# A change to a kernel

A Trainium2 kernel in Tile for eight cores. Each change is traced through the code before it is run; then its result is given, and at the end why.

## The inputs

From the reference program:

~~~python
kernel_name = 'mk_recurrent_d1_jaxref_r8_108117'
~~~

The reference program's inputs, by name, type and shape, before any split over the cores:

~~~text
L0_attn_x: bfloat16 [8, 512, 128]
L0_attn_Wq: bfloat16 [128, 128]
L0_attn_bq: bfloat16 [128]
L0_attn_Wdown: bfloat16 [128, 32]
L0_attn_bdown: bfloat16 [32]
L0_attn_Wup: bfloat16 [32, 256]
L0_attn_bup: bfloat16 [256]
L0_attn_Wout: bfloat16 [128, 128]
L0_attn_bout: bfloat16 [128]
L0_ffn_ln1_weight: bfloat16 [128]
L0_ffn_ln1_bias: bfloat16 [128]
L0_ffn_ln2_weight: bfloat16 [128]
L0_ffn_ln2_bias: bfloat16 [128]
L0_ffn_qkv_weight: bfloat16 [192, 128]
L0_ffn_proj_weight: bfloat16 [128, 128]
L0_ffn_router_weight: bfloat16 [128, 8]
L0_ffn_moe_w1: bfloat16 [8, 128, 256]
L0_ffn_moe_w2: bfloat16 [8, 256, 128]
~~~

## The kernel

This version passes the check below.

~~~python
import numpy as np
import ml_dtypes
from concourse import bass, mybir
from concourse import libnrt
BF = mybir.dt.bfloat16
F32 = mybir.dt.float32
HF = mybir.dt.float16
ACT = mybir.ActivationFunctionType
ALU = mybir.AluOpType
AX = mybir.AxisListType
EPS = 1e-05
CAP = 1280.0
NEG = -1.0e30
def input_shard_spec():
    return {"L0_attn_x": (None, ("core_a", "core_b", "hbm"), None)}
def _constants():
    p = np.arange(128)
    ident = np.eye(128, dtype=np.float32)
    same = p[:, None] // 32 == p[None, :] // 32
    strict = (same & (p[:, None] < p[None, :])).astype(np.float32)
    incl = (same & (p[:, None] <= p[None, :])).astype(np.float32)
    ind = np.zeros((128, 2, 8), np.float32)
    for sh in range(2):
        for s4 in range(4):
            ind[s4 * 32 : (s4 + 1) * 32, sh, sh * 4 + s4] = 1.0
    lo = np.zeros((4, 4, 8), np.float32)
    hi = np.zeros((4, 8, 8), np.float32)
    for s in range(4):
        lo[s, s + 1 :, :] = NEG
        hi[s, s + 5 :, :] = NEG
    mask = np.broadcast_to(np.concatenate([lo.reshape(-1), hi.reshape(-1)]), (128, 384))
    packed = np.concatenate([ident, strict, incl, ind.reshape(128, 16), mask], axis=1)
    pre = np.zeros((8, 64, 2, 128), np.float32)
    for c in range(8):
        for c2 in range(8):
            for s2 in range(8):
                for s in range(8):
                    if s2 < s or (s2 == s and c2 < c):
                        pre[c, c2 * 8 + s2, s // 4, (s % 4) * 32 : (s % 4 + 1) * 32] = 1.0
    return packed.astype(ml_dtypes.bfloat16), pre.reshape(8, 64, 256).astype(ml_dtypes.bfloat16)
def _routes(arm):
    rank = arm.logical % 8
    base = arm.logical - rank
    phys = [libnrt.logical_to_physical_core_id(base + r) for r in range(8)]
    masks = {r: libnrt.get_dma_mask_from_physical(phys[r], phys[0]) for r in range(1, 8)}
    return rank, libnrt.PhysicalAddress.from_phys(phys[0]), masks
def kernel(tc, ins, outs):
    nc = tc.nc
    out = outs[0]
    I = {k.replace("L0_", ""): v for k, v in ins.items()}
    packed_np, pre_np = _constants()
    packed_d = nc.inline_tensor(packed_np, name="packed_consts")
    pre_d = nc.inline_tensor(pre_np, name="prefix_masks")
    groups = [list(range(8))]
    isq = float(1.0 / np.sqrt(8.0))
    with (
        tc.sbuf_pool(name="sb", bufs=1) as sb,
        tc.psum_pool(name="psh", bufs=1) as psh,
        tc.psum_pool(name="psa", bufs=3) as psa,
        tc.psum_pool(name="psb", bufs=3) as psb,
    ):
        written_order = tc.manual_schedule(
            engines={mybir.EngineType.PE, mybir.EngineType.Activation, mybir.EngineType.DVE})
        written_order.__enter__()
        def T(shape, dt, name):
            return sb.tile(shape, dt, name=name)
        def A(shape, dt=F32):
            return psa.tile(shape, dt, tag="a", name="a")
        def B(shape, dt=F32):
            return psb.tile(shape, dt, tag="b", name="b")
        x = T([128, 4, 128], BF, "x")
        nc.sync.dma_start(
            out=x[:].rearrange("p (sh c) h -> p sh (c h)", sh=2),
            in_=I["attn_x"][:, :, :].rearrange("(sh s) (bh bl) h -> (s bh) sh (bl h)", sh=2, bl=2))
        cst = T([128, 784], BF, "cst")
        nc.scalar.dma_start(out=cst[:], in_=packed_d[:, :])
        ident = cst[:, 0:128]
        strict = cst[:, 128:256]
        incl = cst[:, 256:384]
        ind = cst[:, 384:400].rearrange("p (i s) -> p i s", i=2)
        mask_lo = cst[:, 400:528]
        mask_hi = cst[:, 528:784]
        wqkv = T([96, 2, 128], BF, "wqkv")
        nc.sync.dma_start(out=wqkv[:], in_=I["ffn_qkv_weight"][:, :].rearrange("(a o) h -> o a h", a=2))
        lnv = T([128, 4], BF, "lnv")
        for k, n in enumerate(["ffn_ln1_weight", "ffn_ln1_bias"]):
            nc.gpsimd.dma_start(out=lnv[:, k : k + 1], in_=I[n][:].unsqueeze(1))
        wdown = T([128, 32], BF, "wdown")
        nc.sync.dma_start(out=wdown[:], in_=I["attn_Wdown"][:, :])
        bdown = T([128, 1], BF, "bdown")
        nc.vector.memset(bdown[:], 1.0)
        nc.gpsimd.dma_start(out=bdown[0:32, :], in_=I["attn_bdown"][:].unsqueeze(1))
        wup = T([128, 256], BF, "wup")
        nc.gpsimd.memset(wup[:], 0.0)
        nc.sync.dma_start(out=wup[0:32, :], in_=I["attn_Wup"][:, :])
        nc.sync.dma_start(out=wup[32:33, :], in_=I["attn_bup"][:].unsqueeze(0))
        wq = T([128, 128], BF, "wq")
        nc.sync.dma_start(out=wq[:], in_=I["attn_Wq"][:, :])
        brow = T([128, 512], BF, "brow")
        nc.gpsimd.memset(brow[:], 0.0)
        nc.sync.dma_start(out=brow[0:1, 0:128], in_=I["attn_bq"][:].unsqueeze(0))
        wproj = T([128, 128], BF, "wproj")
        nc.sync.dma_start(out=wproj[:], in_=I["ffn_proj_weight"][:, :])
        w1 = T([128, 8, 256], BF, "w1")
        nc.sync.dma_start(out=w1[:], in_=I["ffn_moe_w1"][:, :, :].rearrange("e h f -> h e f"))
        w2 = T([128, 8, 2, 128], BF, "w2")
        nc.sync.dma_start(out=w2[:], in_=I["ffn_moe_w2"][:, :, :].rearrange("e (f a) h -> f e a h", a=2))
        wout = T([128, 128], BF, "wout")
        nc.sync.dma_start(out=wout[:], in_=I["attn_Wout"][:, :])
        bout = T([128, 128], BF, "bout")
        nc.sync.dma_start(out=bout[:], in_=I["attn_bout"][:].unsqueeze(0).to_broadcast([128, 128]))
        V, S, P, G = nc.vector, nc.scalar, nc.tensor, nc.gpsimd
        S.preload_act_table_set("natural_log_exp_and_others")
        wdT = T([128, 128], BF, "wdT")
        V.memset(wdT[:], 0.0)
        fill = T([128, 512], BF, "fill")
        V.memset(fill[:], 0.0)
        ones = T([128, 128], BF, "ones")
        V.memset(ones[:], 0.0)
        V.memset(ones[0:1, :], 1.0)
        eps1 = T([128, 2], F32, "eps1")
        V.memset(eps1[:, 0:1], EPS * EPS)
        V.memset(eps1[:, 1:2], EPS)
        idh = T([128, 128], HF, "idh")
        def warm(n, cols=512):
            warm_ps = B([128, cols])
            for _ in range(n):
                P.matmul(warm_ps[:], fill[:, 0:128], fill[:, 0:cols], start=True, stop=True)
        def mm(o, lhsT, rhs, start, stop):
            return P.matmul(o, lhsT, rhs, start=start, stop=stop, skip_group_check=True)
        def stats(src, n, name):
            st = T([128, n, 6], F32, name + "_st")
            mv = T([128, n, 2], F32, name + "_mv")
            for i in range(n):
                V.bn_stats(st[:, i, :], src[:, i, :])
            for i in range(n):
                V.bn_aggr(mv[:, i, :], st[:, i, :])
            return mv
        lnf = T([128, 4], F32, "lnf")
        xn = T([128, 4, 128], HF, "xn")
        xm = T([128, 4, 128], HF, "xm")
        lnT = T([128, 512], HF, "lnT")
        qk2 = T([128, 8, 128], HF, "qk2")
        v2 = T([128, 8, 8, 8], HF, "v2")
        xnT = T([128, 512], BF, "xnT")
        lv = T([128, 2, 4], F32, "lv")
        rs = T([128, 2, 4], F32, "rs")
        mvs = [stats(x[:, 2 * sh : 2 * sh + 2, :], 2, f"ln1{sh}") for sh in range(2)]
        warm(7)
        V.tensor_copy(lnf[:, 0:2], lnv[:, 0:2])
        tpd = B([32, 128], BF)
        P.transpose(tpd[:], wdown[:], ident)
        def root(v, sh, exp):
            t = slice(2 * sh, 2 * sh + 2)
            if exp:
                S.activation(rs[:, v, t], lv[:, v, t], ACT.Exp, scale=-0.5)
            elif v:
                S.activation(lv[:, 1, t], mvs[sh][:, :, 1], ACT.Ln, bias=eps1[:, 1:2])
            else:
                S.activation(lv[:, 0, t], mvs[sh][:, :, 1], ACT.Ln, bias=eps1[:, 0:1], scale=1.0 + EPS)
        root(0, 0, False)
        S.copy(idh[:], ident)
        root(0, 0, True)
        root(0, 1, False)
        root(1, 0, False)
        root(0, 1, True)
        root(1, 1, False)
        S.copy(wdT[0:32, :], tpd[:])
        S.activation(rs[:, 1, :], lv[:, 1, :], ACT.Exp, scale=-0.5)
        def normalise(eng, dst, v, i):
            eng.tensor_scalar(dst[:, i, :], x[:, i, :], mvs[i // 2][:, i % 2, 0:1], rs[:, v, i : i + 1],
                              op0=ALU.subtract, op1=ALU.mult)
        wt = T([128, 2, 192], BF, "wt")
        wtp = [A([128, 96], BF) for hh in range(2)]
        tv = [wtp[hh][:].rearrange("p (g c) -> p g c", g=2) for hh in range(2)]
        for hh in range(2):
            P.transpose(wtp[hh][:], wqkv[:, hh, :], ident[0:96, 0:96])
        lnT_ps = [A([128, 256], HF), B([128, 256], HF)]
        for i in range(4):
            normalise(V, xm, 0, i)
            P.transpose(lnT_ps[i // 2][:].rearrange("h (s bl bh) -> h bl s bh", s=4, bl=2)[:, i % 2], xm[:, i, :], idh[:])
        for hh in range(2):
            S.copy(wt[:, hh, 0:64].rearrange("p (g c) -> p g c", g=2), tv[hh][:, :, 0:32])
            S.copy(wt[:, hh, 64:128].rearrange("p (g q d) -> p g q d", g=2, q=4),
                   tv[hh][:, :, 32:40].unsqueeze(2).to_broadcast([128, 2, 4, 8]))
        for sh in range(2):
            S.activation(lnT[:, sh * 256 : (sh + 1) * 256], lnT_ps[sh][:], ACT.Identity,
                         bias=lnf[:, 1:2], scale=lnf[:, 0:1])
        pw = B([128, 2, 256])
        mm(pw[:, 0], wdT[:], wup[:], True, True)
        mm(pw[:, 1], bdown[:].to_broadcast([128, 128]), wup[:], True, True)
        for i in range(4):
            normalise(V, xn, 1, i)
        wpn = T([128, 2, 128], BF, "wpn")
        for j in range(2):
            G.tensor_copy(wpn[:, :, j * 64 : (j + 1) * 64].rearrange("p a (d c) -> p a d c", d=8),
                          wproj[:].rearrange("p (a c d) -> p a d c", a=2, c=8))
        wp = T([128, 2, 2, 128], BF, "wp")
        G.memset(wp[:], 0.0)
        for k, n in enumerate(["ffn_ln2_weight", "ffn_ln2_bias"]):
            nc.gpsimd.dma_start(out=lnv[:, k + 2 : k + 3], in_=I[n][:].unsqueeze(1))
        wr = T([128, 8], BF, "wr")
        nc.gpsimd.dma_start(out=wr[:], in_=I["ffn_router_weight"][:, :])
        pre = T([64, 2, 128], BF, "pre")
        pid = nc.gpsimd.partition_id()
        nc.gpsimd.dma_start(
            out=pre[:], in_=pre_d[bass.ds(pid, 1), :, :].rearrange("a k (i t) -> (a k) i t", i=2))
        G.tensor_copy(lnf[:, 2:4], lnv[:, 2:4])
        iota8 = T([128, 4, 2, 8], F32, "iota8")
        G.iota(iota8[:], pattern=[[0, 8], [1, 8]], base=0, channel_multiplier=0, allow_small_or_imprecise_dtypes=True)
        def qk_heads(sh):
            pq = A([128, 4, 128])
            for s in range(4):
                for hh in range(2):
                    mm(pq[hh * 64 : (hh + 1) * 64, s, :], lnT[:, (sh * 4 + s) * 64 : (sh * 4 + s + 1) * 64],
                       wt[:, hh, 0:128], True, True)
            return pq
        def qk_evac(sh, pq):
            S.copy(qk2[:, sh * 4 : sh * 4 + 4, :], pq[:])
        wkv = T([128, 256], BF, "wkv")
        def kv_weights(lo):
            for c, p, dst in ((0, 128, wkv[:, 0:256]), (1, 1, brow[0:1, 256:512])):
                pwv = pw[0:p, c].rearrange("p (g c) -> p g c", c=16)
                if lo:
                    S.copy(dst[:, 0:128].rearrange("p (g d) -> p g d", d=8), pwv[:, :, 0:8])
                else:
                    S.copy(dst[:, 128:256].rearrange("p (d g) -> p d g", d=8),
                           pwv[:, :, 8:16].rearrange("p g d -> p d g"))
        for hh in range(2):
            V.tensor_copy(wt[:, hh, 128:192].rearrange("p (d g q) -> p d g q", d=8, g=2),
                          tv[hh][:, :, 40:48].rearrange("p g d -> p d g").unsqueeze(3).to_broadcast([128, 8, 2, 4]))
        pq0 = qk_heads(0)
        qk_evac(0, pq0)
        tp = B([128, 512], HF)
        for i in range(4):
            P.transpose(tp[:, i * 128 : (i + 1) * 128], xn[:, i, :], idh[:])
        V.tensor_copy(xnT[:], tp[:])
        pq1 = qk_heads(1)
        kv_weights(True)
        qk_evac(1, pq1)
        def v_heads():
            pq = A([128, 8, 64])
            for s in range(8):
                for hh in range(2):
                    mm(pq[hh * 64 : (hh + 1) * 64, s, :], lnT[:, s * 64 : (s + 1) * 64], wt[:, hh, 128:192], True, True)
            return pq
        st = {}
        def products(sh):
            nt, mask = ((4, mask_lo), (8, mask_hi))[sh]
            pr = T([128, 4, nt, 64], HF, f"pr2_{sh}")
            V.tensor_tensor(
                pr[:], qk2[:, sh * 4 : sh * 4 + 4, 0:64].unsqueeze(2).to_broadcast([128, 4, nt, 64]),
                qk2[:, 0:nt, 64:128].unsqueeze(1).to_broadcast([128, 4, nt, 64]), op=ALU.mult)
            st[sh] = (nt, mask, pr)
        def pair_scores(sh, d0=0, d1=8):
            nt, mask, pr = st[sh][:3]
            if d0 == 0:
                sc = A([128, 4, nt, 8])
                st[sh] += (sc,)
                mm(sc[:].rearrange("p s t h -> p (s t h)"), ident, mask, True, False)
            sc = st[sh][3]
            scf = sc[:].rearrange("p s t h -> p (s t h)")
            for d in range(d0, d1):
                mm(scf, idh[:], pr[:].rearrange("p s t (h d) -> p (s t h) d", d=8)[:, :, d], False, d == 7)
            if d1 == 8:
                st[sh] = (nt, sc)
        def softmax(sh):
            nt, sc = st[sh]
            nm = T([128, 4, 8], BF, f"nm2_{sh}")
            V.tensor_reduce(nm[:], sc[:].rearrange("p s t h -> p s h t"), axis=AX.X, op=ALU.max, negate=True)
            mm(sc[:], ident, nm[:].unsqueeze(2).to_broadcast([128, 4, nt, 8]), False, True)
            e2 = T([128, 4, nt, 8], HF, f"e2_{sh}")
            S.activation(e2[:].rearrange("p s t h -> p (s t h)"), sc[:].rearrange("p s t h -> p (s t h)"),
                         ACT.Exp, scale=isq)
            st[sh] = (nt, e2)
        def denominator(sh):
            nt, e2 = st[sh]
            ao = A([128, 5, 64])
            zp = ao[:, 4, 0:32].rearrange("p (s h) -> p s h", h=8)
            for t in range(nt):
                mm(zp, idh[:], e2[:, :, t, :], t == 0, t == nt - 1)
            rz = T([128, 4, 8], F32, f"rz2_{sh}")
            S.activation(rz[:], zp, ACT.Ln)
            S.activation(rz[:], rz[:], ACT.Exp, scale=-1.0)
            st[sh] = (nt, e2, ao, rz)
        def values(sh, t0, t1):
            nt, e2, ao, rz = st[sh]
            for t in range(t0, t1):
                s0 = max(t - 4 * sh, 0)
                pv = T([128, 4 - s0, 8, 8], HF, f"pv{sh}_{t}")
                V.tensor_tensor(
                    pv[:], e2[:, s0:4, t, :].unsqueeze(2).to_broadcast([128, 4 - s0, 8, 8]),
                    v2[:, t].unsqueeze(1).to_broadcast([128, 4 - s0, 8, 8]), op=ALU.mult)
                mm(ao[:, s0:4, :], idh[:], pv[:].rearrange("p s d h -> p s (d h)"), t == 0, t == nt - 1)
        h1 = [psh.tile([128, 2, 128], F32, name=f"h1_{k}") for k in range(2)]
        xl = T([128, 4, 128], HF, "xl")
        l2T = T([128, 512], HF, "l2T")
        def project(sh):
            nt, e2, ao, rz = st[sh]
            aos = T([128, 4, 64], HF, f"aos{sh}")
            V.tensor_tensor(
                aos[:].rearrange("p s (d h) -> p s d h", d=8), ao[:, 0:4, :].rearrange("p s (d h) -> p s d h", d=8),
                rz[:].unsqueeze(2).to_broadcast([128, 4, 8, 8]), op=ALU.mult)
            aoT = T([128, 2, 128], HF, f"aoT{sh}")
            tp = A([128, 2, 128], HF)
            for m in range(2):
                P.transpose(tp[:, m, :], aos[:, 2 * m : 2 * m + 2, :].rearrange("p s c -> p (s c)"), idh[:])
            S.copy(aoT[:], tp[:])
            st[sh] = aoT
        def project_out(sh):
            aoT = st[sh]
            for s4 in range(4):
                for bl in range(2):
                    for hh in range(2):
                        c0 = hh * 64 + bl * 32
                        mm(h1[sh][s4 * 32 : (s4 + 1) * 32, bl, :], aoT[:, s4 // 2, c0 : c0 + 32],
                           wp[:, hh, s4 % 2, :], False, hh == 1)
        def ln2_stats(sh):
            mv2 = stats(h1[sh], 2, f"ln2{sh}")
            rb = T([128, 2], F32, f"rb{sh}")
            S.activation(rb[:], mv2[:, :, 1], ACT.Ln, bias=eps1[:, 1:2])
            S.activation(rb[:], rb[:], ACT.Exp, scale=-0.5)
            st[sh] = (mv2, rb)
        nmr = T([128, 2], F32, "nmr")
        def ln2_apply(sh):
            mv2, rb = st[sh]
            if sh == 0:
                V.scalar_tensor_tensor(nmr[:], mv2[:, :, 0], -1.0, rb[:], op0=ALU.mult, op1=ALU.mult)
            for i in range(2):
                if sh == 0:
                    S.activation(xl[:, i, :], h1[0][:, i, :], ACT.Identity, bias=nmr[:, i : i + 1], scale=rb[:, i : i + 1])
                else:
                    V.tensor_scalar(xl[:, 2 + i, :], h1[1][:, i, :], mv2[:, i, 0:1], rb[:, i : i + 1],
                                    op0=ALU.subtract, op1=ALU.mult)
        def ln2_transpose(sh):
            tp = A([128, 256], HF)
            for i in range(2):
                P.transpose(tp[:, i * 128 : (i + 1) * 128], xl[:, 2 * sh + i, :], idh[:])
            S.activation(l2T[:, sh * 256 : (sh + 1) * 256], tp[:], ACT.Identity, bias=lnf[:, 3:4], scale=lnf[:, 2:3])
        def logits(sh):
            lg = A([128, 2, 8])
            for i in range(2):
                mm(lg[:, i, :], l2T[:, (2 * sh + i) * 128 : (2 * sh + i + 1) * 128], wr[:], True, True)
            st[sh] = lg
        mx = T([128, 4, 8], F32, "mx")
        mi = T([128, 4, 8], mybir.dt.uint32, "mi")
        pick = T([128, 4, 2, 8], F32, "pick")
        sel = T([128, 2, 2, 8], BF, "sel")
        self_ = sel[:].rearrange("p a b e -> p (a b) e")
        def route(sh):
            lg = st[sh]
            for i in range(2):
                V.max(mx[:, 2 * sh + i, :], lg[:, i, :])
            for i in range(2):
                V.max_index(mi[:, 2 * sh + i, :], mx[:, 2 * sh + i, :], lg[:, i, :])
        def select():
            V.tensor_tensor(pick[:], iota8[:], mi[:, :, 0:2].unsqueeze(3).to_broadcast([128, 4, 2, 8]), op=ALU.is_equal)
            V.tensor_tensor(self_, pick[:, :, 0], pick[:, :, 1], op=ALU.add)
        q1 = T([128, 4, 128], BF, "q1")
        k1 = T([128, 4, 128], BF, "k1")
        v1 = T([128, 4, 128], BF, "v1")
        e1 = T([128, 4, 16, 9, 16], BF, "e1")
        rz1 = T([128, 4, 16], F32, "rz1")
        nm1 = T([128, 4, 16], BF, "nm1")
        pr1 = [T([128, 2048], BF, f"pr1_{i}") for i in range(4)]
        every = [pr1[k][:].rearrange("p (r f) -> p r f", r=8) for k in range(2)]
        av = T([128, 4, 128], BF, "av")
        def heads(dst, w, c, evac=True):
            pq = B([128, 4, 128])
            mm(pq[:], ones[:], brow[:, c : c + 128].unsqueeze(1).to_broadcast([128, 4, 128]), True, False)
            for i in range(4):
                mm(pq[:, i, :], xnT[:, i * 128 : (i + 1) * 128], w, False, i == 3)
            if evac:
                S.copy(dst[:], pq[:])
            return pq
        def qk(eng, i, h0, h1_):
            n = h1_ - h0
            eng.tensor_tensor(
                pr1[i][:, h0 * 128 : h1_ * 128].rearrange("p (h g d) -> p h g d", h=n, g=16),
                q1[:, i, h0 * 8 : h1_ * 8].rearrange("p (h d) -> p h d", d=8).unsqueeze(2).to_broadcast([128, n, 16, 8]),
                k1[:, i, :].rearrange("p (g d) -> p g d", d=8).unsqueeze(1).to_broadcast([128, n, 16, 8]),
                op=ALU.mult)
        sc1 = {}
        def fold_products(i):
            v = pr1[i][:].rearrange("p (c d) -> p c d", d=8)
            G.tensor_tensor(v[:, :, 0:4], v[:, :, 0:4], v[:, :, 4:8], op=ALU.add)
        def scores(i, d0, d1):
            first = i // 2 not in sc1
            if first:
                sc1[i // 2] = B([128, 2, 256])
            for d in range(d0, d1):
                mm(sc1[i // 2][:, i % 2, :], ident, pr1[i][:].rearrange("p (c d) -> p c d", d=8)[:, :, d],
                   first and d == 0, False)
        def row_max(k):
            t = slice(2 * k, 2 * k + 2)
            V.tensor_reduce(nm1[:, t, :], sc1[k][:].rearrange("p i (h g) -> p i h g", g=16), axis=AX.X, op=ALU.max, negate=True)
        def shift(k):
            t = slice(2 * k, 2 * k + 2)
            mm(sc1[k][:], ident, nm1[:, t, :].rearrange("p i h -> p (i h)").unsqueeze(2).to_broadcast([128, 32, 16]),
               False, True)
        def exp1(k):
            t = slice(2 * k, 2 * k + 2)
            return S.activation(e1[:, t, :, 8, :].rearrange("p i h g -> p (i h) g"),
                                sc1[k][:].rearrange("p i (h g) -> p (i h) g", g=16), ACT.Exp, scale=isq)
        def weigh(eng, i, h0=0, h1_=16):
            n = h1_ - h0
            eng.tensor_tensor(
                e1[:, i, h0:h1_, 0:8, :], e1[:, i, h0:h1_, 8:9, :].to_broadcast([128, n, 8, 16]),
                v1[:, i, :].rearrange("p (d g) -> p d g", d=8).unsqueeze(1).to_broadcast([128, n, 8, 16]),
                op=ALU.mult)
        oc1 = {}
        e1p = T([128, 4, 144, 8], BF, "e1p")
        def fold(eng, i):
            v = e1[:, i].rearrange("p h d g -> p (h d) g")
            eng.tensor_tensor(e1p[:, i], v[:, :, 0:8], v[:, :, 8:16], op=ALU.add)
        quarter = set()
        def fold2(eng, i):
            eng.tensor_tensor(e1p[:, i, :, 0:4], e1p[:, i, :, 0:4], e1p[:, i, :, 4:8], op=ALU.add)
            quarter.add(i)
        def gather1(i):
            k = i // 2
            first = k not in oc1
            if first:
                oc1[k] = B([128, 2, 144])
            n = 4 if i in quarter else 8
            for g in range(n):
                mm(oc1[k][:, i % 2, :], ident, e1p[:, i, :, g], first and g == 0, not first and g == n - 1)
        def divide1(k):
            t = slice(2 * k, 2 * k + 2)
            rz = rz1[:, t, :].rearrange("p i h -> p (i h)")
            o = oc1[k][:].rearrange("p i (h d) -> p (i h) d", d=9)
            V.reciprocal(rz, o[:, :, 8])
            V.tensor_tensor(av[:, t, :].rearrange("p i (h d) -> p (i h) d", d=8), o[:, :, 0:8],
                            rz.unsqueeze(2).to_broadcast([128, 32, 8]), op=ALU.mult)
        avT = T([128, 512], BF, "avT")
        so = T([128, 4, 128], BF, "so")
        def output_transpose():
            tp = B([128, 512], BF)
            for i in range(4):
                P.transpose(tp[:, i * 128 : (i + 1) * 128], av[:, i, :], ident)
            V.tensor_copy(avT[:], tp[:])
        def output1():
            pso = B([128, 4, 128])
            for i in range(4):
                mm(pso[:, i, :], avT[:, i * 128 : (i + 1) * 128], wout[:], True, True)
            V.tensor_tensor(so[:], pso[:], bout[:].unsqueeze(1).to_broadcast([128, 4, 128]), op=ALU.add)
        gl = T([128, 2, 8, 2, 256], BF, "gl")
        w1v = w1[:].rearrange("p e (f a) -> p e a f", a=2)
        ov = out[:, :, :].rearrange("(sh s) (r bh bl) h -> sh s bh r (bl h)", sh=2, r=8, bl=2)
        w_ = T([128, 4, 8], F32, "w_")
        def fc1(k, e):
            f1 = A([128, 2, 256])
            for a in range(2):
                mm(f1[:, a, :], w1v[:, e, a, :], l2T[:, k * 256 : (k + 1) * 256], True, True)
            return S.activation(gl[:, k, e], f1[:], ACT.Gelu_apprx_tanh)
        f2s, fws = {}, {}
        def fc2(k, i, eg, e0=0, e1=4, banks=1):
            if e0 == 0:
                f2s[k, i, eg] = [(A if k else B)([128, 4 // banks, 128]) for _ in range(banks)]
            n = 4 // len(f2s[k, i, eg])
            for e in range(e0, e1):
                for a in range(2):
                    mm(f2s[k, i, eg][e // n][:, e % n, :], gl[:, k, eg * 4 + e, a, i * 128 : (i + 1) * 128],
                       w2[:, eg * 4 + e, a, :], a == 0, a == 1)
        def scale(k, i, eg, nv=4):
            f2 = f2s[k, i, eg]
            n = 4 // len(f2)
            fw = T([128, 4, 128], BF, f"fw{k}{eg}{i}")
            fws[k, i, eg] = fw
            w4 = w_[:, 2 * k + i, eg * 4 : eg * 4 + 4]
            if nv:
                V.tensor_tensor(fw[:, 0:nv], f2[0][:, 0:nv], w4[:, 0:nv].unsqueeze(2).to_broadcast([128, nv, 128]), op=ALU.mult)
            for e in range(nv, 4):
                S.activation(fw[:, e, :], f2[e // n][:, e % n, :], ACT.Copy, scale=w4[:, e : e + 1])
        def pair(eng, k, i, eg):
            fw = fws[k, i, eg]
            eng.tensor_tensor(fw[:, 0:2], fw[:, 0:2], fw[:, 2:4], op=ALU.add)
        def acc(k, i, eg, n=2):
            for e in range(n):
                mm(h1[k][:, i, :], ident, fws[k, i, eg][:, e, :], False, eg == 1 and e == n - 1)
        gate = T([128, 4, 128], BF, "gate")
        def silu(k, i0, i1):
            t = slice(2 * k + i0, 2 * k + i1)
            S.activation(gate[:, t, :], h1[k][:, i0:i1, :], ACT.Silu)
        def gated(k, i0, i1):
            t = slice(2 * k + i0, 2 * k + i1)
            V.tensor_tensor(gate[:, t, :], gate[:, t, :], so[:, t, :], op=ALU.mult)
        def residual(k, i0, i1):
            t = slice(2 * k + i0, 2 * k + i1)
            V.tensor_tensor(every[k][:, 0, i0 * 128 : i1 * 128], gate[:, t, :].rearrange("p i h -> p (i h)"),
                            x[:, t, :].rearrange("p i h -> p (i h)"), op=ALU.add)
        def store_own(k):
            nc.sync.dma_start(out=ov[k][:, :, 0, :], in_=every[k][:, 0, :])
        def store(k):
            queues = ((nc.sync, nc.scalar, nc.sync, nc.gpsimd), (nc.scalar, nc.sync, nc.scalar, nc.sync))[k]
            for s, eng in enumerate(queues):
                eng.dma_start(out=ov[k, s][:, 1:8, :], in_=every[k][s * 32 : (s + 1) * 32, 1:8, :])
        products(0)
        v_ps = v_heads()
        heads(q1, wq[:], 0)
        heads(k1, wkv[:, 0:128], 256)
        S.copy(v2[:].rearrange("p t d h -> p t (d h)"), v_ps[:])
        pair_scores(0)
        products(1)
        qk(G, 1, 8, 16)
        qk(G, 3, 0, 16)
        fold_products(3)
        kv_weights(False)
        pair_scores(1, 0, 2)
        softmax(0)
        pair_scores(1, 2, 8)
        qk(V, 0, 0, 16)
        denominator(0)
        scores(0, 0, 4)
        softmax(1)
        v1_ps = heads(v1, wkv[:, 128:256], 384, False)
        values(0, 0, 4)
        S.copy(v1[:], v1_ps[:])
        denominator(1)
        for k in range(2):
            mm(h1[k][:], idh[:], xn[:, 2 * k : 2 * k + 2, :], True, False)
        qk(V, 1, 0, 8)
        for hh in range(2):
            tp = B([128, 128], BF)
            P.transpose(tp[:], wpn[:, hh, :], ident)
            S.copy(wp[0:64, hh, 0, :], tp[0:64, :])
            S.copy(wp[64:128, hh, 1, :], tp[64:128, :])
        values(1, 0, 2)
        scores(0, 4, 5)
        values(1, 2, 4)
        project(0)
        scores(0, 5, 6)
        values(1, 4, 6)
        scores(0, 6, 7)
        values(1, 6, 8)
        project_out(0)
        qk(V, 2, 0, 8)
        scores(0, 7, 8)
        scores(1, 0, 1)
        project(1)
        ln2_stats(0)
        scores(1, 1, 5)
        qk(V, 2, 8, 16)
        project_out(1)
        scores(1, 5, 8)
        ln2_apply(0)
        ln2_stats(1)
        scores(2, 0, 4)
        row_max(0)
        ln2_transpose(0)
        scores(2, 4, 8)
        scores(3, 0, 4)
        ln2_apply(1)
        row_max(1)
        shift(0)
        logits(0)
        exp1(0)
        ln2_transpose(1)
        shift(1)
        weigh(G, 1, 8, 16)
        last_exp = exp1(1)
        route(0)
        logits(1)
        weigh(V, 0, 0, 2)
        S.preload_act_table_set("gelu_apprx_tanh_and_others")
        fc1(0, 0)
        warm(3, 256)
        route(1)
        select()
        fc1(0, 1)
        pc = A([8, 8])
        for i in range(4):
            last_pc = mm(pc[:], ind[:, i // 2, :], sel[:, i // 2, i % 2, :], i == 0, i == 3)
        weigh(V, 0, 2, 6)
        cnt = T([8, 8], BF, "cnt")
        counted = V.tensor_copy(cnt[:], pc[:])
        call = T([64, 8], BF, "call")
        exchange = tc.collective(replica_groups=groups, shared_outs=[call[:], pr1[0][:], pr1[1][:]], sems=3)
        cc = exchange.__enter__()
        inc = cc.remote_dma_broadcast_einops(call[:], cnt[:], remote_sem=cc.sems[0], repeat="R s e -> S (R s) e")
        sent = nc.cur_bb.bb.instructions[-1]
        cc.wait_inc(cc.sems[0], inc, acquire=[call[:]])
        after_sent = tc.issue_after(sent)
        after_sent.__enter__()
        dl = T([128, 4, 1], F32, "dl")
        th = T([128, 4, 1], F32, "th")
        w0 = T([128, 4, 8], F32, "w0")
        G.tensor_tensor(dl[:], mx[:, :, 0:1], mx[:, :, 1:2], op=ALU.subtract)
        G.tensor_tensor(w0[:], pick[:, :, 0], pick[:, :, 1], op=ALU.subtract)
        weigh(G, 2, 8, 16)
        rk = B([128, 2, 2, 8])
        mm(rk[:], strict, sel[:], True, False)
        mm(rk[:, :, 0, :], strict, sel[:, :, 1, :], False, False)
        mm(rk[:, :, 1, :], incl, sel[:, :, 0, :], False, False)
        weigh(V, 0, 6, 16)
        fold(V, 0)
        weigh(V, 1, 0, 8)
        fold(V, 1)
        fold2(G, 1)
        weigh(V, 2, 0, 8)
        fold(G, 2)
        S.activation(th[:], dl[:], ACT.Tanh, scale=0.5)
        for e in range(2, 5):
            fc1(0, e)
        gather1(0)
        fc1(0, 5)
        fc2(0, 0, 0, 0, 1)
        V.scalar_tensor_tensor(w0[:], w0[:], 0.5, th[:].to_broadcast([128, 4, 8]), op0=ALU.mult, op1=ALU.mult)
        weigh(V, 3, 0, 4)
        V.scalar_tensor_tensor(w0[:], self_, 0.5, w0[:], op0=ALU.mult, op1=ALU.add)
        weigh(V, 3, 4, 16)
        fc1(0, 6)
        fc2(0, 0, 0, 1, 4)
        fc1(0, 7)
        for sh in range(2):
            mm(rk[:, sh], pre[:, sh, :], call[:].unsqueeze(1).to_broadcast([64, 2, 8]), False, sh == 1)
        V.scalar_tensor_tensor(w_[:], rk[:].rearrange("p a b e -> p (a b) e"), CAP, w0[:], op0=ALU.is_lt, op1=ALU.mult)
        fc1(1, 0)
        fc1(1, 1)
        gather1(1)
        divide1(0)
        fold(V, 3)
        scale(0, 0, 0)
        fold2(G, 3)
        pair(G, 0, 0, 0)
        fold2(V, 2)
        fc1(1, 2)
        fc2(0, 1, 0, 0, 2)
        fc1(1, 3)
        fc2(0, 1, 0, 2, 4)
        fc1(1, 4)
        scale(0, 1, 0)
        pair(G, 0, 1, 0)
        fc1(1, 5)
        fc1(1, 6)
        fc2(0, 0, 1, 0, 2)
        fc1(1, 7)
        S.preload_act_table_set("silu_and_others")
        fc2(0, 0, 1, 2, 4)
        gather1(2)
        gather1(3)
        scale(0, 0, 1)
        divide1(1)
        pair(G, 0, 0, 1)
        fc2(0, 1, 1)
        scale(0, 1, 1)
        fc2(1, 1, 0)
        scale(1, 1, 0, 0)
        pair(G, 1, 1, 0)
        output_transpose()
        fc2(1, 0, 0)
        scale(1, 0, 0, 0)
        fc2(1, 0, 1)
        scale(1, 0, 1)
        output1()
        acc(0, 0, 0)
        acc(0, 1, 0)
        acc(0, 0, 1)
        acc(0, 1, 1, 4)
        fc2(1, 1, 1, banks=2)
        silu(0, 0, 2)
        gated(0, 0, 2)
        scale(1, 1, 1, 2)
        residual(0, 0, 2)
        acc(1, 1, 0)
        acc(1, 0, 0, 4)
        acc(1, 0, 1, 4)
        acc(1, 1, 1, 4)
        silu(1, 0, 1)
        silu(1, 1, 2)
        gated(1, 0, 1)
        gated(1, 1, 2)
        residual(1, 0, 2)
        after_sent.__exit__(None, None, None)
        written_order.__exit__(None, None, None)
        for k in range(2):
            store_own(k)
        for arm in tc.SwitchCoreId([mybir.EngineType.Pool], n=128):
            rank, dst, masks = _routes(arm)
            for k in range(2):
                if rank:
                    cc.remote_dma(
                        every[k][:, rank, :], every[k][:, 0, :], remote_sem=cc.sems[1 + k],
                        pid=dst.pnc, routing_id=dst.rid, dma_engine_mask=masks[rank])
                else:
                    cc.wait_inc(cc.sems[1 + k], sum(bin(m).count("1") for m in masks.values()), acquire=[pr1[k][:]])
        for k in range(2):
            store(k)
        exchange.__exit__(None, None, None)
~~~

## The check

Each version is built for the chip and then run in the instruction-level simulator with its race detector on. The run must end, and the outputs must be finite and agree with the reference within bounds. A version can fail by a data race, a semaphore race, a deadlock, NaN or inf, wrong values, a read of memory that it has not written, or a refusal by the build. The simulator fills memory that was never written with NaN and refuses most reads of bytes that still belong to an earlier tile. Tile gives a tile its slot at its first write; tiles of one tag take their slots in the order in which the code first writes them, while other ready work may be reordered; a deadlock over slots is found when the kernel is built.

## Change 1, to the kernel above

~~~diff
--- before.py
+++ after.py
@@ -417,14 +417,14 @@
         def fold2(eng, i):
             eng.tensor_tensor(e1p[:, i, :, 0:4], e1p[:, i, :, 0:4], e1p[:, i, :, 4:8], op=ALU.add)
             quarter.add(i)
-        def gather1(i):
+        def gather1(i, g0=0, g1=8, folded=True):
             k = i // 2
-            first = k not in oc1
-            if first:
+            if k not in oc1:
                 oc1[k] = B([128, 2, 144])
-            n = 4 if i in quarter else 8
-            for g in range(n):
-                mm(oc1[k][:, i % 2, :], ident, e1p[:, i, :, g], first and g == 0, not first and g == n - 1)
+            n = 4 if i in quarter else 8 if folded else 16
+            src = e1p[:, i] if folded else e1[:, i].rearrange("p h d g -> p (h d) g")
+            for g in range(g0, min(g1, n)):
+                mm(oc1[k][:, i % 2, :], ident, src[:, :, g], i % 2 == 0 and g == 0, i % 2 == 1 and g == n - 1)
         def divide1(k):
             t = slice(2 * k, 2 * k + 2)
             rz = rz1[:, t, :].rearrange("p i h -> p (i h)")
@@ -448,8 +448,8 @@
         w1v = w1[:].rearrange("p e (f a) -> p e a f", a=2)
         ov = out[:, :, :].rearrange("(sh s) (r bh bl) h -> sh s bh r (bl h)", sh=2, r=8, bl=2)
         w_ = T([128, 4, 8], F32, "w_")
-        def fc1(k, e):
-            f1 = A([128, 2, 256])
+        def fc1(k, e, pool=A):
+            f1 = pool([128, 2, 256])
             for a in range(2):
                 mm(f1[:, a, :], w1v[:, e, a, :], l2T[:, k * 256 : (k + 1) * 256], True, True)
             return S.activation(gl[:, k, e], f1[:], ACT.Gelu_apprx_tanh)
@@ -593,16 +593,17 @@
         mm(rk[:, :, 0, :], strict, sel[:, :, 1, :], False, False)
         mm(rk[:, :, 1, :], incl, sel[:, :, 0, :], False, False)
         weigh(V, 0, 6, 16)
-        fold(V, 0)
         weigh(V, 1, 0, 8)
         fold(V, 1)
         fold2(G, 1)
         weigh(V, 2, 0, 8)
         fold(G, 2)
         S.activation(th[:], dl[:], ACT.Tanh, scale=0.5)
-        for e in range(2, 5):
-            fc1(0, e)
-        gather1(0)
+        fc1(0, 2)
+        fc1(0, 3, B)
+        gather1(0, 0, 8, False)
+        fc1(0, 4)
+        gather1(0, 8, 16, False)
         fc1(0, 5)
         fc2(0, 0, 0, 0, 1)
         V.scalar_tensor_tensor(w0[:], w0[:], 0.5, th[:].to_broadcast([128, 4, 8]), op0=ALU.mult, op1=ALU.mult)
@@ -623,7 +624,6 @@
         scale(0, 0, 0)
         fold2(G, 3)
         pair(G, 0, 0, 0)
-        fold2(V, 2)
         fc1(1, 2)
         fc2(0, 1, 0, 0, 2)
         fc1(1, 3)
@@ -637,6 +637,7 @@
         fc1(1, 7)
         S.preload_act_table_set("silu_and_others")
         fc2(0, 0, 1, 2, 4)
+        fold2(V, 2)
         gather1(2)
         gather1(3)
         scale(0, 0, 1)
~~~

### Trace

1. Hunks in order.
   - `gather1` gains `g0, g1, folded`. It may read `e1` instead of `e1p`, its start and stop flags are rewritten, and it touches PSUM tag "b" through `oc1[k]`.
   - `fc1` gains `pool=A`, so its `f1` tile may come from tag "b".
   - `fold(V, 0)` goes. `fc1(0, 3, B)` takes a "b" slot, and `gather1(0)` becomes two calls of eight slices around `fc1(0, 4)`.
   - `fold2(V, 2)` leaves its place after `pair(G, 0, 0, 0)` and reappears just before `gather1(2)`.

2. Loop counts of `gather1`. The expression `4 if i in quarter else 8 if folded else 16` parses as 4, else (8 or 16).
   - Tile 0: `fold2` is never called on 0, so 0 is not in `quarter`; `folded=False` gives n = 16. The first call runs g = 0..7, the second `range(8, min(16, 16))`, g = 8..15. All sixteen are covered once.
   - Tile 1: `fold2(G, 1)` is traced earlier, so n = 4 and `range(0, min(8, 4))` gives 0..3.
   - Tiles 2 and 3: is 2 in `quarter` when `gather1(2)` is traced? The moved `fold2(V, 2)` stands one line above it, so n = 4. `fold2(G, 3)` is earlier, so n = 4. The set is filled in Python trace order, which closes this.

3. Flags. Old start was `first and g == 0`; new start is `i % 2 == 0 and g == 0`.
   - Tile 0: True at g = 0 only. The second call begins at g = 8, so it does not start again and the first eight sums survive.
   - Tile 1: start is always False, stop at g = 3.
   - Tiles 2 and 3: start at i = 2, g = 0; stop at i = 3, g = 3.
   By the Trainium skill's PSUM page, a first matmul clears the written bits of the whole bank over its quadrants, and later columns with a clear bit are overwritten. Tile 1's half of `oc1[0]` therefore overwrites at g = 0 and adds for g = 1..3. `fc1(0, 4)` between the two calls starts groups in a tile of tag "a", which is another bank, so it cannot clear tile 0's bits.

4. Operand of the unfolded gather. `e1` is [128, 4, 16, 9, 16] bf16, so `e1[:, i].rearrange("p h d g -> p (h d) g")` is [128, 144, 16], and `src[:, :, g]` has 144 columns at a step of 16 elements. The output `oc1[0][:, 0, :]` is [128, 144] fp32; the tile takes 2·144·4 = 1152 bytes, under one 2 KiB bank. `ident` is bf16, as is the moving operand. The stride affects speed at most.

5. Who writes `e1[:, 0]` before it is read? `exp1(0)` writes the d = 8 plane for tiles 0 and 1. `weigh(V, 0, 0, 2)`, `weigh(V, 0, 2, 6)` and `weigh(V, 0, 6, 16)` write d = 0..7 for heads 0..15. All precede the gather in the text, so the PE read depends on them. No later line writes `e1[:, 0]`, so no write-after-read arises.
   Is `e1p[:, 0]` now read unwritten? Its former readers were the gather of tile 0 alone; `fold2` acts only on 1, 2 and 3. No read remains.

6. Value of tile 0. The removed fold computed v[g] + v[g+8] rounded to bf16, and eight slices were then summed. Now all sixteen are summed in fp32 PSUM by the identity matmul. The sum is the same with fewer roundings, and column 8 of each head still holds the exp sum for `divide1(0)`.

7. Tag "b" slots, three of them. Order of first writes near the change: `sc1[0]`, `sc1[1]`, `warm_ps` of `warm(3, 256)`, `rk`, `f1(0,3)`, `oc1[0]`, `f2(0,0,0)`, `f2(0,1,0)`, `f2(0,0,1)`, `oc1[1]`, `f2(0,1,1)`.
   - `sc1[0]` and `sc1[1]` end with `exp1(0)` and `exp1(1)`; `warm_ps` ends with its own matmuls. All are earlier in their queues, so `rk`, `f1(0,3)` and `oc1[0]` get slots.
   - `f2(0,0,0)` is the fourth: `rk` lives until the `w_` line and `oc1[0]` until `divide1(0)`, both later in the text. Can it get a slot? Only `f1(0,3)` can leave, and its last reader is the Gelu of `fc1(0, 3)`, before the Gelus of (0,4) and (0,5) on ACT.
   - Does that Gelu wait on anything behind `fc2(0, 0, 0, 0, 1)` on PE? It follows the Tanh into `th`, which needs `dl` on G, which needs `mx` from `route(1)` and the ordering after `sent`. `sent` needs `cnt`, from `pc`, whose matmuls are earlier on PE. No edge leads back, so no cycle forms.

8. Later "b" tiles. `f2(0,1,0)` needs one of `rk`, `oc1[0]`, `f2(0,0,0)`. The `w_` line frees `rk`; it needs the `pre` matmuls, earlier on PE, and `w0`. `f2(0,0,1)` can take the slot of `oc1[0]`, freed by `divide1(0)` after `gather1(1)`, or of `f2(0,0,0)`, freed by `scale(0, 0, 0)`; both are earlier. `oc1[1]` finds another slot, freed by `scale(0, 0, 0)` or `scale(0, 1, 0)`. `f2(0,0,1)` is freed by `scale(0, 0, 1)`, which comes later, but it is not needed yet.

9. The moved `fold2(V, 2)` on DVE. The order is now `scale(0, 0, 0)`, `scale(0, 1, 0)`, `fold2(V, 2)`, `scale(0, 0, 1)`, `divide1(1)`. Could `gather1(2)` on PE wait on it while it waits on PE? It waits for `fold(G, 2)`, which needs `weigh(V, 2, 0, 8)` and `weigh(G, 2, 8, 16)`. `scale(0, 1, 0)` before it needs `fc2(0, 1, 0, 2, 4)`, earlier on PE than `gather1(2)`. No cycle. The bytes `e1p[:, 2, :, 0:4]` have one writer after the fold and are read by the gather after it; Tile's semaphores order G, DVE and PE.

10. Tag "a". `fc1(0, 3)` leaves it, so the sequence is `f1(0,1)`, `pc`, `f1(0,2)`, `f1(0,4)`, `f1(0,5)`. Each `f1` is released by its own Gelu, and `pc` by the `counted` copy, earlier on DVE. The Gelus keep the order 2, 3, 4, 5 on ACT, and `gl[:, 0, 3]` is written as before. The `f1` shape [128, 2, 256] fp32 is 2048 bytes, one bank in either pool.

11. Collective and semaphores. No changed line touches `cc.sems`, `call`, `cnt` or `pr1`. `issue_after` acts on the engine of `sent`, and no instruction of G is added or dropped. SBUF allocation does not grow, since `e1p` keeps its size.

12. Weighing. No fault was found. The riskiest new access is the "b" slot for `f2(0,0,0)` while `rk` and `oc1[0]` are live; it closes on `S.activation(gl[:, k, e], f1[:], ACT.Gelu_apprx_tanh)` of `fc1(0, 3, B)`, which frees the third slot without waiting on later PE work. The split accumulation closes on the start test with g == 0. The forecast is that the version passes.

Verdict before the run: it passes the check (chance of passing: 93 in 100).

### Result

The version passed the check.

## Why change 1 passed

A near version read memory that it had not written, or went out of bounds:

~~~text
concourse.bass_interp.WorkerFailure: Worker process crashed during simulation: 1 (exit code 1), 2 (exit code 1), 3 (exit code 1), 4 (exit code 1), 5 (exit code 1), 6 (exit code 1), 7 (exit code 1), 8 (exit code 1)
Worker 1 raised RuntimeError: Attempt to read data for psum tensor b_622 (id: 37) accessed memory that's potentially conflicting with
- b_573 (line 70, id: 32)
(The other workers' errors are in this exception's `raised`, and on stderr.)
~~~

From that version to this one:

~~~diff
--- before.py
+++ after.py
@@ -420,11 +420,10 @@
         def gather1(i, g0=0, g1=8, folded=True):
             k = i // 2
-            first = k not in oc1
-            if first:
+            if k not in oc1:
                 oc1[k] = B([128, 2, 144])
             n = 4 if i in quarter else 8 if folded else 16
             src = e1p[:, i] if folded else e1[:, i].rearrange("p h d g -> p (h d) g")
             for g in range(g0, min(g1, n)):
-                mm(oc1[k][:, i % 2, :], ident, src[:, :, g], first and g == 0, i % 2 == 1 and g == n - 1)
+                mm(oc1[k][:, i % 2, :], ident, src[:, :, g], i % 2 == 0 and g == 0, i % 2 == 1 and g == n - 1)
         def divide1(k):
             t = slice(2 * k, 2 * k + 2)
@@ -602,5 +601,4 @@
         S.activation(th[:], dl[:], ACT.Tanh, scale=0.5)
         fc1(0, 2)
-        gather1(0, 0, 0, False)
         fc1(0, 3, B)
         gather1(0, 0, 8, False)
~~~

The place most likely to break was the start flag of tile 0's gather, now that the gather is split in two. `i % 2 == 0 and g == 0` gives a start exactly once per bank: at g = 0 of tile 0 (or 2). The second call runs g = 8..15 and adds, and tile 1 or 3 never starts.

The near version set `first = k not in oc1` and started on `first and g == 0`. Its extra `gather1(0, 0, 0, False)` created `oc1[0]` with `range(0, 0)`, so it issued no matmul. On `gather1(0, 0, 8, False)` `first` was then False, and no matmul of the bank started. The Trainium skill's PSUM page says such a matmul accumulates wherever an earlier one left the written bit set.

The message fits: a matmul on `b_622` (likely `oc1[0]`) tried to read, as an accumulation does, data that still belonged to an earlier "b" tile, `b_573`. Which tile that was is not named. Here the start matmul overwrites instead.

The early call could not reserve a slot either, since a tile gets its slot at its first write. The passing version drops it. The remaining slots suffice because the Gelu of `fc1(0, 3, B)` releases its tile without later PE work.

On a chip. No chip run of this version is shown, and a pass in the simulator leaves that open.

The trace in hindsight. The forecast was right. Step 3 decided it: start once at tile 0's g = 0, none at g = 8 or in tile 1.

Step 8 holds: in the text the `w_` line, `divide1(0)` and `scale(0, 0, 0)` free `rk`, `oc1[0]` and `f2(0,0,0)` before `f2(0,1,0)` is first written, and `scale(0, 1, 0)` frees that tile before `f2(0,0,1)`. In step 7 "later in the text" holds for both releases.

Step 7 is false in its list: between `sc1[0]` and `sc1[1]` the code first writes three more "b" tiles, `v1_ps` and the `tp` of each of the two `wpn` transposes. Their copies on ACT come before the changed lines and free them, so the step's conclusion stands. The pass settles the doubt about slots and cycles in steps 7 to 9.

To carry over. When a PSUM accumulation is split over several calls, check that exactly one matmul issued in the bank starts the group, and that its flag does not depend on whether the tile object already exists where a call that issues no matmul can have created it.
